# A change to a kernel

A Trainium2 kernel in raw Bass. Each change is traced through the code before it is run; then its result is given, and at the end why.

## The inputs

From the reference program:

~~~python
kernel_name = 'mk_xattn_ffn_d1_seqx_r8_e0f634'
~~~

The reference program's inputs, by name, type and shape:

~~~text
x: float32 [128, 64, 128]
ctx_1024: float32 [128, 64, 128]
mask_BxS2_bf0: bool [128, 64]
L0_xattn_Wq: float32 [128, 1024]
L0_xattn_Wk: float32 [128, 1024]
L0_xattn_Wv: float32 [128, 1024]
L0_xattn_Wo: float32 [1024, 128]
L0_xattn_bo: float32 [128]
L0_ffn_w_gate: float32 [512, 128]
L0_ffn_w_up: float32 [512, 128]
L0_ffn_w_down: float32 [128, 512]
~~~

## The kernel

This version passes the check below.

~~~python
import math
from contextlib import ExitStack
import numpy as np
import concourse.bass as bass
from concourse import mybir
F32 = mybir.dt.float32
F32R = mybir.dt.float32r
BF16 = mybir.dt.bfloat16
U8 = mybir.dt.uint8
ALU = mybir.AluOpType
ACT = mybir.ActivationFunctionType
AX = mybir.AxisListType.X
P = 128
FLT_MAX = float(np.finfo(np.float32).max)
ROUND = 1.5 * 2.0**23
EPS_LN = 1e-5
EPS_Q = 1e-5
QMAX = 127.0
def build(nc, x, ctx, mask, wq, wk, wv, wo, bo, w_gate, w_up, w_down, ident, causal, chooser, out):
    B, S, D = x.shape
    INNER = wq.shape[1]
    DH = 64
    H = INNER // DH
    HP = H // 2
    F = w_gate.shape[0]
    FB = F // P
    PAIRS = B * S // P
    GP = 4
    GROUPS = PAIRS // GP
    BODY = 2 * GP
    BODIES = PAIRS // BODY
    BANK = 512
    SCALE = DH ** -0.5
    assert D == P and 2 * S == P and H == 16 and PAIRS % BODY == 0 and F == BANK
    tok = lambda a: a.rearrange("b s d -> (b s) d").rearrange("(g q p) d -> g p q d", q=GP, p=P)
    x_g, ctx_g, out_g = tok(x), tok(ctx), tok(out)
    with ExitStack() as es:
        sb = lambda name, shape, dt=F32: es.enter_context(nc.sbuf_tensor(name, shape, dt))
        sem = lambda name: es.enter_context(nc.semaphore(name))
        ps = lambda name, n: es.enter_context(nc.psum_tensor(name, [P, n * BANK], F32))
        ps_s = ps("ps_s", 2)
        ps_kv = ps("ps_kv", 2)
        ps_a = ps("ps_a", 1)
        ps_b = ps("ps_b", 1)
        ps_g = ps("ps_g", 1)
        ps_u = ps("ps_u", 1)
        id_sb = sb("id_sb", [P, P])
        causal_sb = sb("causal_sb", [P, S])
        bo_sb = sb("bo_sb", [P, D])
        m_hi = sb("m_hi", [P, 2, HP, D], F32R)
        m_lo = sb("m_lo", [P, 2, HP, D], F32R)
        n_sb = sb("n_sb", [P, 2, HP, D])
        wg_t = sb("wg_t", [P, F], BF16)
        wu_t = sb("wu_t", [P, F], BF16)
        wd_t = sb("wd_t", [P, FB, D], BF16)
        ws = sb("ws", [P, 3])
        ws_rec = sb("ws_rec", [P, 3])
        ws_half = sb("ws_half", [P, 1])
        neg_half = sb("neg_half", [P, 1])
        neg_round = sb("neg_round", [P, 1])
        bias_sb = sb("bias_sb", [P, PAIRS, S])
        ctx_in = [sb(f"ctx_in{i}", [P, GP, D]) for i in range(2)]
        x_in = [sb(f"x_in{i}", [P, GP, D]) for i in range(2)]
        x_res = [sb(f"x_res{i}", [P, GP, D]) for i in range(2)]
        xn = [sb(f"xn{i}", [P, GP, D]) for i in range(2)]
        ctx_t = [sb(f"ctx_t{i}", [P, GP * P]) for i in range(2)]
        xn_t = [sb(f"xn_t{i}", [P, GP * P]) for i in range(2)]
        ct_hi = sb("ct_hi", [P, GP * P], F32R)
        ct_lo = sb("ct_lo", [P, GP * P], F32R)
        kp = [sb(f"kp{i}", [P, H, GP * P]) for i in range(2)]
        x1 = [sb(f"x1_{i}", [P, GP, D]) for i in range(2)]
        vp = [sb(f"vp{i}", [P, 2, HP, D]) for i in range(2)]
        prob = [sb(f"prob{i}", [P, H, S]) for i in range(2)]
        prob_t = sb("prob_t", [P, HP, P])
        row_max = [sb(f"row_max{i}", [P, H]) for i in range(2)]
        row_sum = sb("row_sum", [P, H])
        row_rec = [sb(f"row_rec{i}", [P, H]) for i in range(2)]
        st1, mv1, ve1, rs1 = sb("st1", [P, 6]), sb("mv1", [P, 2]), sb("ve1", [P, 1]), sb("rs1", [P, 1])
        st2, mv2, ve2, rs2 = sb("st2", [P, 6]), sb("mv2", [P, 2]), sb("ve2", [P, 1]), sb("rs2", [P, 1])
        xn2 = sb("xn2", [P, D])
        xq = sb("xq", [P, D])
        xq_t = sb("xq_t", [P, P], BF16)
        amax2, clip2, qs2 = sb("amax2", [P, 1]), sb("clip2", [P, 1]), sb("qs2", [P, 1])
        g_half = sb("g_half", [P, 4])
        h_scale = sb("h_scale", [P, 4])
        o_scale = sb("o_scale", [P, 4])
        tanh_sb = sb("tanh_sb", [P, F])
        gated = sb("gated", [P, F])
        hid = sb("hid", [P, F])
        hid_q = sb("hid_q", [P, F])
        hid_t = sb("hid_t", [P, FB, P], BF16)
        amax3, clip3, rec3, qs3 = (sb(n, [P, 1]) for n in ("amax3", "clip3", "rec3", "qs3"))
        scratch = kp[1][:, :, :].rearrange("p a b -> p (a b)")
        cut = lambda i, n=1024: scratch[:, i * 1024:i * 1024 + n]
        w_raw = [cut(0), cut(1), cut(2)]
        w_t = [cut(3 + i).rearrange("p (a d) -> p a d", d=D) for i in range(3)]
        wo_sb = cut(6).rearrange("p (a d) -> p a d", d=D)
        f_raw = kp[0][:, :, :].rearrange("p a b -> p (a b)")[:, 0:3 * F].rearrange("p (w f) -> p w f", w=3)
        tern = [hid, hid_q, gated]
        ones_sb = xn2
        f_sum = row_sum
        mask_u8 = sb("mask_u8", [2, PAIRS * S], U8)
        mask_bf = sb("mask_bf", [2, PAIRS * S], BF16)
        choose_f = sb("choose_f", [2, P])
        choose = sb("choose", [2, P], BF16)
        wqkv_in, wo_in, ffn_in, id_in, mask_in, small_in = (sem(n) for n in (
            "wqkv_in", "wo_in", "ffn_in", "id_in", "mask_in", "small_in"))
        ctx_loaded = [sem(f"ctx_loaded{i}") for i in range(2)]
        x_loaded = [sem(f"x_loaded{i}") for i in range(2)]
        xres_loaded = [sem(f"xres_loaded{i}") for i in range(2)]
        stored = [sem(f"stored{i}") for i in range(2)]
        const_set, absum_done, mean_ready, mean_done, tern_step = (sem(n) for n in (
            "const_set", "absum_done", "mean_ready", "mean_done", "tern_step"))
        wt_ready, wt_act, wt_dve, tern_t, tern_evac = (sem(n) for n in (
            "wt_ready", "wt_act", "wt_dve", "tern_t", "tern_evac"))
        m_ready, m_hi_done, m_lo_done, n_ready, n_done = (sem(n) for n in (
            "m_ready", "m_hi_done", "m_lo_done", "n_ready", "n_done"))
        mask_step, maskrow_ready, bias_done = sem("mask_step"), sem("maskrow_ready"), sem("bias_done")
        ctxt_ready, xnt_ready, k_ready, v_ready, scores_ready = (sem(n) for n in (
            "ctxt_ready", "xnt_ready", "k_ready", "v_ready", "scores_ready"))
        pt_ready, attn_ready, xqt_ready, gate_ready, up_ready, ht_ready, down_ready = (sem(n) for n in (
            "pt_ready", "attn_ready", "xqt_ready", "gate_ready", "up_ready", "ht_ready", "down_ready"))
        ctxt_evac, xnt_evac, k_evac, v_evac, pt_evac, xqt_evac, ht_evac, exp_done, tanh_done = (sem(n) for n in (
            "ctxt_evac", "xnt_evac", "k_evac", "v_evac", "pt_evac", "xqt_evac", "ht_evac", "exp_done", "tanh_done"))
        ctlo_ready, biased, max_done, sum_step, ln1_step, xn_ready = (sem(n) for n in (
            "ctlo_ready", "biased", "max_done", "sum_step", "ln1_step", "xn_ready"))
        x1_done, ln2_step, xq_ready, h_step, hq_ready, x2_done = (sem(n) for n in (
            "x1_done", "ln2_step", "xq_ready", "h_step", "hq_ready", "x2_done"))
        shifted, normed, rstd1_done, rstd2_done, xres_ready = (sem(n) for n in (
            "shifted", "normed", "rstd1_done", "rstd2_done", "xres_ready"))
        LN1_STEPS, LN2_STEPS, H_STEPS = 3, 9, 7
        def live(it, c, back=0):
            return not isinstance(it, int) or 0 <= BODY * it + c - back < PAIRS
        def group_ahead(it, c, n):
            return not isinstance(it, int) or 2 * it + c // GP + n < GROUPS
        def slots(eng, slot, tail):
            for c in range(BODY):
                slot(0, c)
            with eng.Fori(1, BODIES - 1) as it:
                for c in range(BODY):
                    slot(it, c)
            for c in range(BODY + tail):
                slot(BODIES - 1, c)
        block = es.enter_context(nc.Block())
        @block.sync
        def _(sp):
            sp.dma_start(id_sb[:], ident).then_inc(id_in, 16)
            for w, dst in zip((wq, wk, wv), w_raw):
                sp.dma_start(dst, w).then_inc(wqkv_in, 16)
            for w, t in enumerate((w_gate, w_up)):
                sp.dma_start(f_raw[:, w, :].rearrange("p (a d) -> p a d", d=D),
                             t.rearrange("(a p) d -> p a d", p=P)).then_inc(ffn_in, 16)
            sp.dma_start(f_raw[:, 2, :], w_down).then_inc(ffn_in, 16)
            sp.dma_start(wo_sb, wo.rearrange("(a p) e -> p a e", p=P)).then_inc(wo_in, 16)
            for g in range(2):
                sp.dma_start(x_in[g][:], x_g[g]).then_inc(x_loaded[g], 16)
                sp.dma_start(ctx_in[g][:], ctx_g[g]).then_inc(ctx_loaded[g], 16)
            sp.dma_start(mask_u8[:, :].rearrange("b (p j) -> b p j", j=S),
                         mask.rearrange("(p b) j -> b p j", b=2)).then_inc(mask_in, 16)
            sp.dma_start(causal_sb[:], causal).then_inc(small_in, 16)
            sp.dma_start(choose_f[:], chooser).then_inc(small_in, 16)
            sp.dma_start(bo_sb[:], bo.rearrange("(o d) -> o d", o=1).broadcast_to([P, D])).then_inc(small_in, 16)
            sp.dma_start(x_res[0][:], x_g[0]).then_inc(xres_loaded[0], 16)
            def group(it, par):
                g = 2 * it + par
                dyn = lambda v, k: v[g + k] if isinstance(it, int) else v[bass.ds(g + k, 1)].rearrange(
                    "o p q d -> (o p) q d")
                if group_ahead(it, par * GP, 2):
                    sp.wait_ge(xn_ready, GP * g + GP)
                    sp.dma_start(x_in[par][:], dyn(x_g, 2)).then_inc(x_loaded[par], 16)
                    sp.wait_ge(ctxt_ready, g + 1)
                    sp.dma_start(ctx_in[par][:], dyn(ctx_g, 2)).then_inc(ctx_loaded[par], 16)
                if group_ahead(it, par * GP, 1):
                    if not isinstance(it, int) or g:
                        sp.wait_ge(x1_done, GP * g)
                    sp.dma_start(x_res[1 - par][:], dyn(x_g, 1)).then_inc(xres_loaded[1 - par], 16)
                if not isinstance(it, int) or g:
                    sp.wait_ge(x2_done, GP * g)
                    sp.dma_start(dyn(out_g, -1), x1[1 - par][:]).then_inc(stored[1 - par], 16)
            for par in range(2):
                group(0, par)
            with sp.Fori(1, BODIES - 1) as it:
                for par in range(2):
                    group(it, par)
            for par in range(2):
                group(BODIES - 1, par)
            sp.wait_ge(x2_done, PAIRS)
            sp.dma_start(out_g[GROUPS - 1], x1[1][:]).then_inc(stored[1], 16)
            for i in range(2):
                sp.wait_ge(stored[i], 16 * BODIES)
        @block.tensor
        def _(pe):
            mm = nc.tensor.matmul
            banks = [ps_s[:, 0:BANK], ps_s[:, BANK:], ps_kv[:, 0:BANK], ps_kv[:, BANK:],
                     ps_a[:, :], ps_b[:, :], ps_g[:, :], ps_u[:, :]]
            pe.wait_ge(id_in, 16)
            pe.wait_ge(wqkv_in, 48)
            for w in range(3):
                for half in range(2):
                    for k in range(4):
                        a = 4 * half + k
                        t = nc.tensor.transpose(banks[2 * w + half][:, k * P:(k + 1) * P],
                                                w_raw[w][:, a * P:(a + 1) * P], id_sb[:])
                    t.then_inc(wt_ready, 1)
            pe.wait_ge(absum_done, 3)
            pe.wait_ge(const_set, 3)
            mm(ps_g[:, 0:3], ones_sb[:], f_sum[:, 0:3], start=True, stop=True).then_inc(mean_ready, 1)
            for w in range(3):
                pe.wait_ge(tern_step, 3 * w + 3)
                if w == 0:
                    pe.wait_ge(mean_done, 1)
                if w == 2:
                    pe.wait_ge(tern_evac, 1)
                dst = (ps_g, ps_u, ps_g)[w]
                for k in range(4):
                    t = nc.tensor.transpose(dst[:, k * P:(k + 1) * P], tern[w][:, k * P:(k + 1) * P], id_sb[:])
                t.then_inc(tern_t, 1)
            pe.wait_ge(wt_act, 3)
            pe.wait_ge(wt_dve, 3)
            for par in range(2):
                r = slice(DH * par, DH * par + DH)
                for half in range(2):
                    for k in range(4):
                        a = 4 * half + k
                        t = mm(banks[2 * par + half][:, k * P:(k + 1) * P], w_t[1][r, a, :], w_t[0][r, a, :],
                               start=True, stop=True)
                    t.then_inc(m_ready, 1)
            pe.wait_ge(wo_in, 16)
            pe.wait_ge(tern_evac, 3)
            for par in range(2):
                r = slice(DH * par, DH * par + DH)
                for half in range(2):
                    for k in range(4):
                        a = 4 * half + k
                        t = mm(banks[4 + 2 * par + half][:, k * P:(k + 1) * P], w_t[2][r, a, :], wo_sb[r, a, :],
                               start=True, stop=True)
                    t.then_inc(n_ready, 1)
            pe.wait_ge(mask_step, 2)
            for k in range(8):
                if k < 4:
                    pe.wait_ge(m_lo_done, k + 1)
                else:
                    pe.wait_ge(n_done, k - 3)
                mm(banks[k], choose[:], mask_bf[:, k * BANK:(k + 1) * BANK],
                   start=True, stop=True).then_inc(maskrow_ready, 1)
            def transpose_group(par):
                for src, dst, done in ((ctx_in, ps_b, ctxt_ready), (xn, ps_a, xnt_ready)):
                    for k in range(GP):
                        t = nc.tensor.transpose(dst[:, k * P:(k + 1) * P], src[par][:, k, :], id_sb[:])
                    t.then_inc(done, 1)
            def k_unit(h, bank):
                dst = ps_kv[:, bank * BANK:(bank + 1) * BANK]
                hi, lo = m_hi[:, h % 2, h // 2, :], m_lo[:, h % 2, h // 2, :]
                mm(dst, hi, ct_hi[:], start=True, stop=False)
                mm(dst, hi, ct_lo[:], start=False, stop=False)
                mm(dst, lo, ct_hi[:], start=False, stop=True).then_inc(k_ready, 1)
            pe.wait_ge(bias_done, 8)
            pe.wait_ge(ctx_loaded[0], 16)
            pe.wait_ge(xn_ready, GP)
            transpose_group(0)
            pe.wait_ge(ctxt_evac, 2)
            pe.wait_ge(ctlo_ready, 1)
            for h in range(H):
                if h >= 2:
                    pe.wait_ge(k_evac, h - 1)
                k_unit(h, h % 2)
            pe.wait_ge(ctx_loaded[1], 16)
            pe.wait_ge(xn_ready, 2 * GP)
            pe.wait_ge(xnt_evac, 1)
            transpose_group(1)
            def slot(it, c):
                s = BODY * it + c
                g, q, par = 2 * it + c // GP, c % GP, c // GP % 2
                def v_unit(u):
                    b, half = u // 2, u % 2
                    if live(it, c, 1) or u:
                        pe.wait_ge(v_evac, 4 * s + u)
                    for h2 in range(2):
                        t = mm(ps_kv[h2 * S:(h2 + 1) * S, 0:BANK],
                               ctx_t[par][:, q * P + b * S:q * P + b * S + S],
                               n_sb[:, h2, 4 * half:4 * half + 4, :].rearrange("p a e -> p (a e)"),
                               start=True, stop=True)
                    t.then_inc(v_ready, 1)
                def v_and_k(units):
                    for u in units:
                        if live(it, c):
                            v_unit(u)
                            if group_ahead(it, c, 1):
                                if q == 0 and u == 0:
                                    pe.wait_ge(ctlo_ready, g + 2)
                                pe.wait_ge(k_evac, 16 + 4 * s + u)
                                k_unit(4 * q + u, 1)
                if live(it, c):
                    if q == 0:
                        pe.wait_ge(k_evac, 16 * g + 16)
                        pe.wait_ge(xnt_evac, g + 1)
                    if live(it, c, 1):
                        pe.wait_ge(biased, s)
                    for half in range(2):
                        for b in range(2):
                            cols = slice(q * P + b * S, q * P + b * S + S)
                            t = mm(ps_s[b * S:(b + 1) * S, half * BANK:(half + 1) * BANK], xn_t[par][:, cols],
                                   kp[par][:, half * 8:half * 8 + 8, cols], start=True, stop=True)
                    t.then_inc(scores_ready, 1)
                if live(it, c, 2):
                    if live(it, c, 3):
                        pe.wait_ge(h_step, H_STEPS * (s - 3) + 2)
                    pe.wait_ge(xq_ready, s - 1)
                    nc.tensor.transpose(ps_u[:, 0:P], xq[:], id_sb[:]).then_inc(xqt_ready, 1)
                if live(it, c) and q == 0 and group_ahead(it, c, 1):
                    pe.wait_ge(ctxt_evac, 2 * g + 4)
                    pe.wait_ge(xnt_evac, g + 2)
                if live(it, c, 3):
                    pe.wait_ge(hq_ready, s - 2)
                    for k in range(FB):
                        t = nc.tensor.transpose(ps_b[:, k * P:(k + 1) * P], hid_q[:, k * P:(k + 1) * P], id_sb[:])
                    t.then_inc(ht_ready, 1)
                def prob_transposes(half, dst):
                    for k in range(4):
                        a = 4 * half + k
                        t = nc.tensor.transpose(
                            dst[:, k * P:(k + 1) * P],
                            prob[(c - 1) % 2][:, 2 * a:2 * a + 2, :].rearrange("p h j -> p (h j)"), id_sb[:])
                    t.then_inc(pt_ready, 1)
                if live(it, c, 1):
                    pe.wait_ge(normed, s)
                    if live(it, c, 2):
                        pe.wait_ge(x1_done, s - 1)
                    prob_transposes(0, ps_a)
                if live(it, c, 3):
                    pe.wait_ge(ht_evac, s - 2)
                    for k in range(FB):
                        t = mm(ps_g[:, 0:D], hid_t[:, k, :], wd_t[:, k, :], start=(k == 0), stop=(k == FB - 1))
                    t.then_inc(down_ready, 1)
                if live(it, c, 1):
                    prob_transposes(1, ps_b)
                v_and_k((0, 1))
                if live(it, c, 1):
                    pe.wait_ge(pt_evac, 2 * s)
                    pe.wait_ge(v_evac, 4 * s)
                    for a in range(HP):
                        for b in range(2):
                            t = mm(ps_a[b * S:(b + 1) * S, 0:D], prob_t[:, a, b * S:(b + 1) * S],
                                   vp[(c - 1) % 2][:, b, a, :], start=(a == 0), stop=(a == HP - 1))
                    t.then_inc(attn_ready, 1)
                if live(it, c, 2):
                    pe.wait_ge(xqt_evac, s - 1)
                    if live(it, c, 3):
                        pe.wait_ge(x2_done, s - 2)
                    mm(ps_g[:, :], xq_t[:], wg_t[:], start=True, stop=True).then_inc(gate_ready, 1)
                    mm(ps_u[:, :], xq_t[:], wu_t[:], start=True, stop=True).then_inc(up_ready, 1)
                v_and_k((2, 3))
                if live(it, c) and q == GP - 1 and group_ahead(it, c, 2):
                    pe.wait_ge(ctx_loaded[par], 16 * (it + 2))
                    pe.wait_ge(xn_ready, GP * g + 3 * GP)
                    pe.wait_ge(x1_done, s)
                    transpose_group(par)
            slots(pe, slot, 4 - 1)
        @block.scalar
        def _(act):
            copy = lambda dst, src, **kw: nc.scalar.activation(dst, src, ACT.Copy, **kw)
            banks = [ps_s[:, 0:BANK], ps_s[:, BANK:], ps_kv[:, 0:BANK], ps_kv[:, BANK:],
                     ps_a[:, :], ps_b[:, :], ps_g[:, :], ps_u[:, :]]
            flat = lambda t: t.rearrange("p a d -> p (a d)")
            for w in range(3):
                act.wait_ge(wt_ready, 2 * w + 1)
                copy(flat(w_t[w][:, 0:4, :]), banks[2 * w]).then_inc(wt_act, 1)
            for w, dst in enumerate((wg_t[:, :], wu_t[:, :], flat(wd_t[:, :, :]))):
                act.wait_ge(tern_t, w + 1)
                copy(dst, (ps_g, ps_u, ps_g)[w][:, :]).then_inc(tern_evac, 1)
            for k in range(4):
                act.wait_ge(m_ready, k + 1)
                copy(flat(m_hi[:, k // 2, 4 * (k % 2):4 * (k % 2) + 4, :]), banks[k], scale=SCALE).then_inc(m_hi_done, 1)
            for k in range(4):
                act.wait_ge(n_ready, k + 1)
                copy(flat(n_sb[:, k // 2, 4 * (k % 2):4 * (k % 2) + 4, :]), banks[4 + k]).then_inc(n_done, 1)
            def take_group(par, g):
                act.wait_ge(ctxt_ready, g + 1)
                copy(ctx_t[par][:], ps_b[:, :]).then_inc(ctxt_evac, 1)
                copy(ct_hi[:], ps_b[:, :]).then_inc(ctxt_evac, 1)
                act.wait_ge(xnt_ready, g + 1)
                copy(xn_t[par][:], ps_a[:, :]).then_inc(xnt_evac, 1)
            def take_k(par, h, n, bank):
                act.wait_ge(k_ready, n)
                copy(kp[par][:, h, :], ps_kv[:, bank * BANK:(bank + 1) * BANK]).then_inc(k_evac, 1)
            take_group(0, 0)
            for h in range(H):
                take_k(0, h, h + 1, h % 2)
            take_group(1, 1)
            def slot(it, c):
                s = BODY * it + c
                g, q, par = 2 * it + c // GP, c % GP, c // GP % 2
                def v_and_k(units):
                    for u in units:
                        if live(it, c):
                            b, half = u // 2, u % 2
                            act.wait_ge(v_ready, 4 * s + u + 1)
                            copy(flat(vp[c % 2][:, b, 4 * half:4 * half + 4, :]), ps_kv[:, 0:BANK]).then_inc(v_evac, 1)
                            if group_ahead(it, c, 1):
                                take_k(1 - par, 4 * q + u, 16 + 4 * s + u + 1, 1)
                if live(it, c, 2):
                    act.wait_ge(xqt_ready, s - 1)
                    nc.scalar.activation(xq_t[:], ps_u[:, 0:P], ACT.Identity, bias=neg_round[:]).then_inc(xqt_evac, 1)
                if live(it, c, 3):
                    act.wait_ge(ht_ready, s - 2)
                    nc.scalar.activation(flat(hid_t[:, :, :]), ps_b[:, :], ACT.Identity,
                                         bias=neg_round[:]).then_inc(ht_evac, 1)
                if live(it, c, 1):
                    for half, src in enumerate((ps_a, ps_b)):
                        act.wait_ge(pt_ready, 2 * s - 1 + half)
                        copy(flat(prob_t[:, 4 * half:4 * half + 4, :]), src[:, :]).then_inc(pt_evac, 1)
                v_and_k((0, 1))
                if live(it, c):
                    act.wait_ge(shifted, s + 1)
                    nc.scalar.activation(prob[c % 2][:], prob[c % 2][:], ACT.Exp).then_inc(exp_done, 1)
                if live(it, c, 2):
                    act.wait_ge(gate_ready, s - 1)
                    act.wait_ge(ln2_step, LN2_STEPS * (s - 1))
                    nc.scalar.activation(tanh_sb[:], ps_g[:, :], ACT.Tanh,
                                         scale=g_half[:, (c - 2) % 4:(c - 2) % 4 + 1]).then_inc(tanh_done, 1)
                v_and_k((2, 3))
                if live(it, c) and q == GP - 1 and group_ahead(it, c, 2):
                    take_group(par, g + 2)
            slots(act, slot, 3)
        @block.vector
        def _(dve):
            v = nc.vector
            v.memset(ones_sb[:], 1.0).then_inc(const_set, 1)
            v.memset(neg_half[:], -0.5).then_inc(const_set, 1)
            v.memset(neg_round[:], -ROUND).then_inc(const_set, 1)
            dve.wait_ge(ffn_in, 48)
            for w in range(3):
                v.tensor_reduce(f_sum[:, w:w + 1], f_raw[:, w, :], AX, ALU.add,
                                apply_absolute_value=True).then_inc(absum_done, 1)
            banks = [ps_s[:, 0:BANK], ps_s[:, BANK:], ps_kv[:, 0:BANK], ps_kv[:, BANK:],
                     ps_a[:, :], ps_b[:, :], ps_g[:, :], ps_u[:, :]]
            flat = lambda t: t.rearrange("p a d -> p (a d)")
            for w in range(3):
                dve.wait_ge(wt_ready, 2 * w + 2)
                v.tensor_copy(flat(w_t[w][:, 4:8, :]), banks[2 * w + 1]).then_inc(wt_dve, 1)
            dve.wait_ge(mean_ready, 1)
            v.tensor_scalar(ws[:], ps_g[:, 0:3], 1.0 / (F * D), EPS_Q, ALU.mult, ALU.max).then_inc(mean_done, 1)
            dve.wait_ge(mean_done, 1)
            v.reciprocal(ws_rec[:], ws[:]).then_inc(mean_done, 1)
            v.tensor_scalar(ws_half[:], ws[:, 0:1], 0.5, None, ALU.mult).then_inc(mean_done, 1)
            dve.wait_ge(mean_done, 3)
            for w in range(3):
                v.tensor_scalar(tern[w][:], f_raw[:, w, :], ws_rec[:, w:w + 1], ROUND,
                                ALU.mult, ALU.add).then_inc(tern_step, 1)
                dve.wait_ge(tern_step, 3 * w + 1)
                v.tensor_scalar(tern[w][:], tern[w][:], ROUND, 1.0, ALU.subtract, ALU.min).then_inc(tern_step, 1)
                dve.wait_ge(tern_step, 3 * w + 2)
                v.tensor_scalar(tern[w][:], tern[w][:], -1.0, None, ALU.max).then_inc(tern_step, 1)
            dve.wait_ge(mask_in, 16)
            dve.wait_ge(small_in, 48)
            v.tensor_copy(mask_bf[:], mask_u8[:]).then_inc(mask_step, 1)
            v.tensor_copy(choose[:], choose_f[:]).then_inc(mask_step, 1)
            for k in range(4):
                dve.wait_ge(m_hi_done, k + 1)
                v.scalar_tensor_tensor(flat(m_lo[:, k // 2, 4 * (k % 2):4 * (k % 2) + 4, :]), banks[k], SCALE,
                                       flat(m_hi[:, k // 2, 4 * (k % 2):4 * (k % 2) + 4, :]).bitcast(F32),
                                       ALU.mult, ALU.subtract).then_inc(m_lo_done, 1)
            def ln1_stats(par, q, t, first):
                if first is not None:
                    dve.wait_ge(x_loaded[par], first)
                v.bn_stats(st1[:], x_in[par][:, q, :]).then_inc(ln1_step, 1)
            def ln1_aggregate(t):
                v.bn_aggr(mv1[:], st1[:]).then_inc(ln1_step, 1)
                dve.wait_ge(ln1_step, LN1_STEPS * t + 2)
                v.tensor_scalar(ve1[:], mv1[:, 1:2], EPS_LN, None, ALU.add).then_inc(ln1_step, 1)
            def ln1_apply(par, q, t):
                dve.wait_ge(rstd1_done, t + 1)
                v.tensor_scalar(xn[par][:, q, :], x_in[par][:, q, :], mv1[:, 0:1], rs1[:],
                                ALU.subtract, ALU.mult).then_inc(xn_ready, 1)
            def split_ctx(par, g):
                dve.wait_ge(ctxt_evac, 2 * g + 2)
                v.tensor_tensor(ct_lo[:], ctx_t[par][:], ct_hi[:].bitcast(F32), ALU.subtract).then_inc(ctlo_ready, 1)
            for t in range(GP):
                ln1_stats(0, t, t, 16 if t == 0 else None)
                dve.wait_ge(ln1_step, LN1_STEPS * t + 1)
                ln1_aggregate(t)
                ln1_apply(0, t, t)
            for k in range(8):
                dve.wait_ge(maskrow_ready, k + 1)
                n = BANK // S
                v.scalar_tensor_tensor(bias_sb[:, k * n:(k + 1) * n, :],
                                       banks[k].rearrange("p (n j) -> p n j", j=S), -FLT_MAX,
                                       causal_sb[:].rearrange("p (o j) -> p o j", o=1).broadcast_to([P, n, S]),
                                       ALU.mult, ALU.min).then_inc(bias_done, 1)
            split_ctx(0, 0)
            for t in range(GP, 2 * GP):
                ln1_stats(1, t - GP, t, 16 if t == GP else None)
                dve.wait_ge(ln1_step, LN1_STEPS * t + 1)
                ln1_aggregate(t)
                ln1_apply(1, t - GP, t)
            def slot(it, c):
                s = BODY * it + c
                g, q, par = 2 * it + c // GP, c % GP, c // GP % 2
                if live(it, c):
                    dve.wait_ge(scores_ready, s + 1)
                    pair_bias = bias_sb[:, s:s + 1, :] if isinstance(it, int) else bias_sb[:, bass.ds(s, 1), :]
                    v.tensor_tensor(prob[c % 2][:], ps_s[:, :].rearrange("p (h j) -> p h j", j=S),
                                    pair_bias.broadcast_to([P, H, S]), ALU.add).then_inc(biased, 1)
                    dve.wait_ge(biased, s + 1)
                    v.tensor_reduce(row_max[c % 2][:], prob[c % 2][:], AX, ALU.max).then_inc(max_done, 1)
                if live(it, c, 3):
                    dve.wait_ge(h_step, H_STEPS * (s - 2))
                    dve.wait_ge(down_ready, s - 2)
                    d = (c - 3) % BODY
                    o = x1[d // GP][:, d % GP, :]
                    v.scalar_tensor_tensor(o, ps_g[:, 0:D], o_scale[:, d % 4:d % 4 + 1], o,
                                           ALU.mult, ALU.add).then_inc(x2_done, 1)
                if live(it, c) and q == 0 and group_ahead(it, c, 1):
                    split_ctx(1 - par, g + 1)
                if live(it, c) and group_ahead(it, c, 2):
                    ln1_stats(par, q, s + BODY, 16 * (it + 2) if q == 0 else None)
                    dve.wait_ge(ln1_step, LN1_STEPS * (s + BODY) + 1)
                if live(it, c):
                    dve.wait_ge(exp_done, s + 1)
                    v.tensor_reduce(row_sum[:], prob[c % 2][:], AX, ALU.add).then_inc(sum_step, 1)
                    if group_ahead(it, c, 2):
                        ln1_aggregate(s + BODY)
                    dve.wait_ge(sum_step, 2 * s + 1)
                    v.reciprocal(row_rec[c % 2][:], row_sum[:]).then_inc(sum_step, 1)
                norm, ffn = live(it, c, 1), live(it, c, 2)
                d = (c - 1) % BODY
                kn, kf = d % 4, (c - 2) % 4
                n, f = LN2_STEPS * (s - 1), H_STEPS * (s - 2)
                x1_d = x1[d // GP][:, kn, :]
                if norm:
                    if kn == 0:
                        if isinstance(it, int):
                            gd = (s - 1) // GP
                            dve.wait_ge(xres_ready, gd + 1)
                            if gd >= 2:
                                dve.wait_ge(stored[gd % 2], 16 * (gd // 2))
                        else:
                            dve.wait_ge(xres_ready, 2 * it + d // GP + 1)
                            dve.wait_ge(stored[d // GP], 16 * it)
                    dve.wait_ge(attn_ready, s)
                    v.tensor_tensor(x1_d, ps_a[:, 0:D], x_res[d // GP][:, kn, :], ALU.add).then_inc(x1_done, 1)
                    dve.wait_ge(x1_done, s)
                    v.bn_stats(st2[:], x1_d).then_inc(ln2_step, 1)
                    dve.wait_ge(ln2_step, n + 1)
                if ffn:
                    dve.wait_ge(tanh_done, s - 1)
                    v.scalar_tensor_tensor(gated[:], tanh_sb[:], 1.0, ps_g[:, :], ALU.add, ALU.mult).then_inc(h_step, 1)
                if norm:
                    v.bn_aggr(mv2[:], st2[:]).then_inc(ln2_step, 1)
                    dve.wait_ge(ln2_step, n + 2)
                    v.tensor_scalar(ve2[:], mv2[:, 1:2], EPS_LN, None, ALU.add).then_inc(ln2_step, 1)
                if ffn:
                    dve.wait_ge(h_step, f + 1)
                    dve.wait_ge(up_ready, s - 1)
                    v.tensor_tensor(hid[:], gated[:], ps_u[:, :], ALU.mult).then_inc(h_step, 1)
                if norm:
                    dve.wait_ge(rstd2_done, s)
                    v.tensor_scalar(xn2[:], x1_d, mv2[:, 0:1], rs2[:], ALU.subtract, ALU.mult).then_inc(ln2_step, 1)
                if ffn:
                    dve.wait_ge(h_step, f + 2)
                    v.tensor_reduce(amax3[:], hid[:], AX, ALU.max, apply_absolute_value=True).then_inc(h_step, 1)
                if norm:
                    dve.wait_ge(ln2_step, n + 4)
                    v.tensor_reduce(amax2[:], xn2[:], AX, ALU.max, apply_absolute_value=True).then_inc(ln2_step, 1)
                if ffn:
                    dve.wait_ge(h_step, f + 3)
                    v.tensor_scalar(clip3[:], amax3[:], h_scale[:, kf:kf + 1], EPS_Q, ALU.mult, ALU.max).then_inc(h_step, 1)
                if norm:
                    dve.wait_ge(ln2_step, n + 5)
                    v.tensor_scalar(clip2[:], amax2[:], EPS_Q, 1.0 / QMAX, ALU.max, ALU.mult).then_inc(ln2_step, 1)
                if ffn:
                    dve.wait_ge(h_step, f + 4)
                    v.reciprocal(rec3[:], clip3[:]).then_inc(h_step, 1)
                if norm:
                    dve.wait_ge(ln2_step, n + 6)
                    v.reciprocal(qs2[:], clip2[:]).then_inc(ln2_step, 1)
                if ffn:
                    dve.wait_ge(h_step, f + 5)
                    v.tensor_scalar(qs3[:], rec3[:], h_scale[:, kf:kf + 1], QMAX, ALU.mult, ALU.mult).then_inc(h_step, 1)
                if norm:
                    v.tensor_scalar(g_half[:, kn:kn + 1], clip2[:], ws_half[:], None, ALU.mult).then_inc(ln2_step, 1)
                    dve.wait_ge(ln2_step, n + 7)
                    if ffn:
                        dve.wait_ge(xqt_ready, s - 1)
                    v.tensor_scalar(xq[:], xn2[:], qs2[:], ROUND, ALU.mult, ALU.add).then_inc(xq_ready, 1)
                if ffn:
                    dve.wait_ge(h_step, f + 6)
                    if live(it, c, 3):
                        dve.wait_ge(ht_ready, s - 2)
                    v.tensor_scalar(hid_q[:], hid[:], qs3[:], ROUND, ALU.mult, ALU.add).then_inc(hq_ready, 1)
                    v.tensor_scalar(o_scale[:, kf:kf + 1], clip3[:], ws[:, 2:3], 1.0 / QMAX,
                                    ALU.mult, ALU.mult).then_inc(h_step, 1)
                if norm:
                    dve.wait_ge(ln2_step, n + 8)
                    v.tensor_scalar(h_scale[:, kn:kn + 1], g_half[:, kn:kn + 1], clip2[:], ws[:, 1:2],
                                    ALU.mult, ALU.mult).then_inc(ln2_step, 1)
                if live(it, c) and group_ahead(it, c, 2):
                    ln1_apply(par, q, s + BODY)
            slots(dve, slot, 3)
        @block.gpsimd
        def _(pool):
            p = nc.gpsimd
            def rstd(dst, src, done):
                p.tensor_tensor(dst[:], src[:], neg_half[:], ALU.pow).then_inc(done, 1)
            def residual(par, g, loaded):
                pool.wait_ge(xres_loaded[par], loaded)
                p.tensor_tensor(x_res[par][:], x_res[par][:],
                                bo_sb[:].rearrange("p (o d) -> p o d", o=1).broadcast_to([P, GP, D]),
                                ALU.add).then_inc(xres_ready, 1)
            pool.wait_ge(const_set, 3)
            for t in range(2 * GP):
                pool.wait_ge(ln1_step, LN1_STEPS * (t + 1))
                rstd(rs1, ve1, rstd1_done)
            pool.wait_ge(small_in, 48)
            def slot(it, c):
                s = BODY * it + c
                q, par = c % GP, c // GP % 2
                rows = lambda t: t[:].rearrange("p (h o) -> p h o", o=1).broadcast_to([P, H, S])
                if live(it, c) and q == 0:
                    residual(par, 2 * it + par, 16 * (it + 1))
                if live(it, c):
                    pool.wait_ge(max_done, s + 1)
                    p.tensor_tensor(prob[c % 2][:], prob[c % 2][:], rows(row_max[c % 2]),
                                    ALU.subtract).then_inc(shifted, 1)
                if live(it, c) and group_ahead(it, c, 2):
                    pool.wait_ge(ln1_step, LN1_STEPS * (s + BODY + 1))
                    rstd(rs1, ve1, rstd1_done)
                if live(it, c):
                    pool.wait_ge(sum_step, 2 * s + 2)
                    p.tensor_tensor(prob[c % 2][:], prob[c % 2][:], rows(row_rec[c % 2]),
                                    ALU.mult).then_inc(normed, 1)
                if live(it, c, 1):
                    pool.wait_ge(ln2_step, LN2_STEPS * (s - 1) + 3)
                    rstd(rs2, ve2, rstd2_done)
            slots(pool, slot, 3)
_INS = ["x", "ctx_1024", "mask_BxS2_bf0", "L0_xattn_Wq", "L0_xattn_Wk", "L0_xattn_Wv", "L0_xattn_Wo",
        "L0_xattn_bo", "L0_ffn_w_gate", "L0_ffn_w_up", "L0_ffn_w_down"]
def kernel(**inputs):
    import concourse.bacc as bacc
    from concourse.bass_utils import run_bass_kernel_spmd
    nc = bacc.Bacc("TRN2", target_bir_lowering=False, num_devices=1)
    arrays, args = {}, []
    for name in _INS:
        a = np.ascontiguousarray(inputs[name])
        arrays[f"in_{name}"] = a
    S = inputs["x"].shape[1]
    i, j = np.arange(P)[:, None] % S, np.arange(S)[None, :]
    arrays["c_ident"] = np.eye(P, dtype=np.float32)
    arrays["c_causal"] = np.where(j > i, -FLT_MAX, 0.0).astype(np.float32)
    arrays["c_chooser"] = (np.arange(P)[None, :] // S == np.arange(2)[:, None]).astype(np.float32)
    for name, a in arrays.items():
        args.append(nc.dram_tensor(name, a.shape, mybir.dt.from_np(a.dtype), kind="ExternalInput").ap())
    out = nc.dram_tensor("out", inputs["x"].shape, F32, kind="ExternalOutput").ap()
    build(nc, *args, out)
    r = run_bass_kernel_spmd(nc, [arrays], core_ids=[0])
    return r.results[0]["out"]
~~~

## The check

Each version is built for the chip and then run in the instruction-level simulator with its race detector on. The run must end, and the outputs must be finite and agree with the reference within bounds. A version can fail by a data race, a semaphore race, a deadlock, NaN or inf, wrong values, a read of memory that it has not written, or a refusal by the build. The simulator fills memory that was never written with NaN and refuses most reads of bytes that still belong to an earlier tile.

## Change 1, to the kernel above

~~~diff
--- before.py
+++ after.py
@@ -327,28 +327,33 @@
                     if live(it, c, 2):
                         pe.wait_ge(x1_done, s - 1)
                     prob_transposes(0, ps_a)
+                if live(it, c, 2):
+                    pe.wait_ge(xqt_evac, s - 1)
+                    mm(ps_g[:, :], xq_t[:], wg_t[:], start=True, stop=True).then_inc(gate_ready, 1)
+                    mm(ps_u[:, :], xq_t[:], wu_t[:], start=True, stop=True).then_inc(up_ready, 1)
+                if live(it, c, 1):
+                    if live(it, c, 3):
+                        pe.wait_ge(ht_evac, s - 2)
+                    prob_transposes(1, ps_b)
+                v_and_k((0,))
                 if live(it, c, 3):
                     pe.wait_ge(ht_evac, s - 2)
+                    if live(it, c, 1):
+                        pe.wait_ge(pt_evac, 2 * s - 1)
                     for k in range(FB):
-                        t = mm(ps_g[:, 0:D], hid_t[:, k, :], wd_t[:, k, :], start=(k == 0), stop=(k == FB - 1))
+                        t = mm(ps_a[:, D:2 * D], hid_t[:, k, :], wd_t[:, k, :], start=(k == 0), stop=(k == FB - 1))
                     t.then_inc(down_ready, 1)
-                if live(it, c, 1):
-                    prob_transposes(1, ps_b)
-                v_and_k((0, 1))
+                v_and_k((1,))
                 if live(it, c, 1):
                     pe.wait_ge(pt_evac, 2 * s)
                     pe.wait_ge(v_evac, 4 * s)
+                    if live(it, c, 3):
+                        pe.wait_ge(x2_done, s - 2)
                     for a in range(HP):
                         for b in range(2):
                             t = mm(ps_a[b * S:(b + 1) * S, 0:D], prob_t[:, a, b * S:(b + 1) * S],
                                    vp[(c - 1) % 2][:, b, a, :], start=(a == 0), stop=(a == HP - 1))
                     t.then_inc(attn_ready, 1)
-                if live(it, c, 2):
-                    pe.wait_ge(xqt_evac, s - 1)
-                    if live(it, c, 3):
-                        pe.wait_ge(x2_done, s - 2)
-                    mm(ps_g[:, :], xq_t[:], wg_t[:], start=True, stop=True).then_inc(gate_ready, 1)
-                    mm(ps_u[:, :], xq_t[:], wu_t[:], start=True, stop=True).then_inc(up_ready, 1)
                 v_and_k((2, 3))
                 if live(it, c) and q == GP - 1 and group_ahead(it, c, 2):
                     pe.wait_ge(ctx_loaded[par], 16 * (it + 2))
@@ -390,14 +395,14 @@
             def slot(it, c):
                 s = BODY * it + c
                 g, q, par = 2 * it + c // GP, c % GP, c // GP % 2
-                def v_and_k(units):
-                    for u in units:
-                        if live(it, c):
-                            b, half = u // 2, u % 2
-                            act.wait_ge(v_ready, 4 * s + u + 1)
-                            copy(flat(vp[c % 2][:, b, 4 * half:4 * half + 4, :]), ps_kv[:, 0:BANK]).then_inc(v_evac, 1)
-                            if group_ahead(it, c, 1):
-                                take_k(1 - par, 4 * q + u, 16 + 4 * s + u + 1, 1)
+                def take_v(u):
+                    if live(it, c):
+                        b, half = u // 2, u % 2
+                        act.wait_ge(v_ready, 4 * s + u + 1)
+                        copy(flat(vp[c % 2][:, b, 4 * half:4 * half + 4, :]), ps_kv[:, 0:BANK]).then_inc(v_evac, 1)
+                def take_k_quarter(u):
+                    if live(it, c) and group_ahead(it, c, 1):
+                        take_k(1 - par, 4 * q + u, 16 + 4 * s + u + 1, 1)
                 if live(it, c, 2):
                     act.wait_ge(xqt_ready, s - 1)
                     nc.scalar.activation(xq_t[:], ps_u[:, 0:P], ACT.Identity, bias=neg_round[:]).then_inc(xqt_evac, 1)
@@ -409,16 +414,21 @@
                     for half, src in enumerate((ps_a, ps_b)):
                         act.wait_ge(pt_ready, 2 * s - 1 + half)
                         copy(flat(prob_t[:, 4 * half:4 * half + 4, :]), src[:, :]).then_inc(pt_evac, 1)
-                v_and_k((0, 1))
-                if live(it, c):
-                    act.wait_ge(shifted, s + 1)
-                    nc.scalar.activation(prob[c % 2][:], prob[c % 2][:], ACT.Exp).then_inc(exp_done, 1)
                 if live(it, c, 2):
                     act.wait_ge(gate_ready, s - 1)
                     act.wait_ge(ln2_step, LN2_STEPS * (s - 1))
                     nc.scalar.activation(tanh_sb[:], ps_g[:, :], ACT.Tanh,
                                          scale=g_half[:, (c - 2) % 4:(c - 2) % 4 + 1]).then_inc(tanh_done, 1)
-                v_and_k((2, 3))
+                take_v(0)
+                take_k_quarter(0)
+                take_v(1)
+                if live(it, c):
+                    act.wait_ge(shifted, s + 1)
+                    nc.scalar.activation(prob[c % 2][:], prob[c % 2][:], ACT.Exp).then_inc(exp_done, 1)
+                take_k_quarter(1)
+                for u in (2, 3):
+                    take_v(u)
+                    take_k_quarter(u)
                 if live(it, c) and q == GP - 1 and group_ahead(it, c, 2):
                     take_group(par, g + 2)
             slots(act, slot, 3)
@@ -503,31 +513,54 @@
                                     pair_bias.broadcast_to([P, H, S]), ALU.add).then_inc(biased, 1)
                     dve.wait_ge(biased, s + 1)
                     v.tensor_reduce(row_max[c % 2][:], prob[c % 2][:], AX, ALU.max).then_inc(max_done, 1)
+                if live(it, c) and q == 0 and group_ahead(it, c, 1):
+                    split_ctx(1 - par, g + 1)
+                ffn, ahead = live(it, c, 2), live(it, c) and group_ahead(it, c, 2)
+                kf, f = (c - 2) % 4, H_STEPS * (s - 2)
+                if ahead:
+                    ln1_stats(par, q, s + BODY, 16 * (it + 2) if q == 0 else None)
+                    dve.wait_ge(ln1_step, LN1_STEPS * (s + BODY) + 1)
+                if ffn:
+                    dve.wait_ge(tanh_done, s - 1)
+                    v.scalar_tensor_tensor(gated[:], tanh_sb[:], 1.0, ps_g[:, :], ALU.add, ALU.mult).then_inc(h_step, 1)
+                if ahead:
+                    ln1_aggregate(s + BODY)
+                if ffn:
+                    dve.wait_ge(h_step, f + 1)
+                    dve.wait_ge(up_ready, s - 1)
+                    v.tensor_tensor(hid[:], gated[:], ps_u[:, :], ALU.mult).then_inc(h_step, 1)
                 if live(it, c, 3):
                     dve.wait_ge(h_step, H_STEPS * (s - 2))
                     dve.wait_ge(down_ready, s - 2)
                     d = (c - 3) % BODY
                     o = x1[d // GP][:, d % GP, :]
-                    v.scalar_tensor_tensor(o, ps_g[:, 0:D], o_scale[:, d % 4:d % 4 + 1], o,
+                    v.scalar_tensor_tensor(o, ps_a[:, D:2 * D], o_scale[:, d % 4:d % 4 + 1], o,
                                            ALU.mult, ALU.add).then_inc(x2_done, 1)
-                if live(it, c) and q == 0 and group_ahead(it, c, 1):
-                    split_ctx(1 - par, g + 1)
-                if live(it, c) and group_ahead(it, c, 2):
-                    ln1_stats(par, q, s + BODY, 16 * (it + 2) if q == 0 else None)
-                    dve.wait_ge(ln1_step, LN1_STEPS * (s + BODY) + 1)
+                if ffn:
+                    dve.wait_ge(h_step, f + 2)
+                    v.tensor_reduce(amax3[:], hid[:], AX, ALU.max, apply_absolute_value=True).then_inc(h_step, 1)
+                    dve.wait_ge(h_step, f + 3)
+                    v.tensor_scalar(clip3[:], amax3[:], h_scale[:, kf:kf + 1], EPS_Q, ALU.mult, ALU.max).then_inc(h_step, 1)
+                    dve.wait_ge(h_step, f + 4)
+                    v.reciprocal(rec3[:], clip3[:]).then_inc(h_step, 1)
+                    dve.wait_ge(h_step, f + 5)
+                    v.tensor_scalar(qs3[:], rec3[:], h_scale[:, kf:kf + 1], QMAX, ALU.mult, ALU.mult).then_inc(h_step, 1)
+                if ahead:
+                    ln1_apply(par, q, s + BODY)
+                if ffn:
+                    dve.wait_ge(h_step, f + 6)
+                    if live(it, c, 3):
+                        dve.wait_ge(ht_ready, s - 2)
+                    v.tensor_scalar(hid_q[:], hid[:], qs3[:], ROUND, ALU.mult, ALU.add).then_inc(hq_ready, 1)
                 if live(it, c):
                     dve.wait_ge(exp_done, s + 1)
                     v.tensor_reduce(row_sum[:], prob[c % 2][:], AX, ALU.add).then_inc(sum_step, 1)
-                    if group_ahead(it, c, 2):
-                        ln1_aggregate(s + BODY)
                     dve.wait_ge(sum_step, 2 * s + 1)
                     v.reciprocal(row_rec[c % 2][:], row_sum[:]).then_inc(sum_step, 1)
-                norm, ffn = live(it, c, 1), live(it, c, 2)
-                d = (c - 1) % BODY
-                kn, kf = d % 4, (c - 2) % 4
-                n, f = LN2_STEPS * (s - 1), H_STEPS * (s - 2)
-                x1_d = x1[d // GP][:, kn, :]
-                if norm:
+                if live(it, c, 1):
+                    d = (c - 1) % BODY
+                    kn, n = d % 4, LN2_STEPS * (s - 1)
+                    x1_d = x1[d // GP][:, kn, :]
                     if kn == 0:
                         if isinstance(it, int):
                             gd = (s - 1) // GP
@@ -543,59 +576,28 @@
                     v.bn_stats(st2[:], x1_d).then_inc(ln2_step, 1)
                     dve.wait_ge(ln2_step, n + 1)
                 if ffn:
-                    dve.wait_ge(tanh_done, s - 1)
-                    v.scalar_tensor_tensor(gated[:], tanh_sb[:], 1.0, ps_g[:, :], ALU.add, ALU.mult).then_inc(h_step, 1)
-                if norm:
+                    v.tensor_scalar(o_scale[:, kf:kf + 1], clip3[:], ws[:, 2:3], 1.0 / QMAX,
+                                    ALU.mult, ALU.mult).then_inc(h_step, 1)
+                if live(it, c, 1):
                     v.bn_aggr(mv2[:], st2[:]).then_inc(ln2_step, 1)
                     dve.wait_ge(ln2_step, n + 2)
                     v.tensor_scalar(ve2[:], mv2[:, 1:2], EPS_LN, None, ALU.add).then_inc(ln2_step, 1)
-                if ffn:
-                    dve.wait_ge(h_step, f + 1)
-                    dve.wait_ge(up_ready, s - 1)
-                    v.tensor_tensor(hid[:], gated[:], ps_u[:, :], ALU.mult).then_inc(h_step, 1)
-                if norm:
                     dve.wait_ge(rstd2_done, s)
                     v.tensor_scalar(xn2[:], x1_d, mv2[:, 0:1], rs2[:], ALU.subtract, ALU.mult).then_inc(ln2_step, 1)
-                if ffn:
-                    dve.wait_ge(h_step, f + 2)
-                    v.tensor_reduce(amax3[:], hid[:], AX, ALU.max, apply_absolute_value=True).then_inc(h_step, 1)
-                if norm:
                     dve.wait_ge(ln2_step, n + 4)
                     v.tensor_reduce(amax2[:], xn2[:], AX, ALU.max, apply_absolute_value=True).then_inc(ln2_step, 1)
-                if ffn:
-                    dve.wait_ge(h_step, f + 3)
-                    v.tensor_scalar(clip3[:], amax3[:], h_scale[:, kf:kf + 1], EPS_Q, ALU.mult, ALU.max).then_inc(h_step, 1)
-                if norm:
                     dve.wait_ge(ln2_step, n + 5)
                     v.tensor_scalar(clip2[:], amax2[:], EPS_Q, 1.0 / QMAX, ALU.max, ALU.mult).then_inc(ln2_step, 1)
-                if ffn:
-                    dve.wait_ge(h_step, f + 4)
-                    v.reciprocal(rec3[:], clip3[:]).then_inc(h_step, 1)
-                if norm:
                     dve.wait_ge(ln2_step, n + 6)
                     v.reciprocal(qs2[:], clip2[:]).then_inc(ln2_step, 1)
-                if ffn:
-                    dve.wait_ge(h_step, f + 5)
-                    v.tensor_scalar(qs3[:], rec3[:], h_scale[:, kf:kf + 1], QMAX, ALU.mult, ALU.mult).then_inc(h_step, 1)
-                if norm:
                     v.tensor_scalar(g_half[:, kn:kn + 1], clip2[:], ws_half[:], None, ALU.mult).then_inc(ln2_step, 1)
                     dve.wait_ge(ln2_step, n + 7)
                     if ffn:
                         dve.wait_ge(xqt_ready, s - 1)
                     v.tensor_scalar(xq[:], xn2[:], qs2[:], ROUND, ALU.mult, ALU.add).then_inc(xq_ready, 1)
-                if ffn:
-                    dve.wait_ge(h_step, f + 6)
-                    if live(it, c, 3):
-                        dve.wait_ge(ht_ready, s - 2)
-                    v.tensor_scalar(hid_q[:], hid[:], qs3[:], ROUND, ALU.mult, ALU.add).then_inc(hq_ready, 1)
-                    v.tensor_scalar(o_scale[:, kf:kf + 1], clip3[:], ws[:, 2:3], 1.0 / QMAX,
-                                    ALU.mult, ALU.mult).then_inc(h_step, 1)
-                if norm:
                     dve.wait_ge(ln2_step, n + 8)
                     v.tensor_scalar(h_scale[:, kn:kn + 1], g_half[:, kn:kn + 1], clip2[:], ws[:, 1:2],
                                     ALU.mult, ALU.mult).then_inc(ln2_step, 1)
-                if live(it, c) and group_ahead(it, c, 2):
-                    ln1_apply(par, q, s + BODY)
             slots(dve, slot, 3)
         @block.gpsimd
         def _(pool):
~~~

### Trace

1. The hunks in order.
 - PE: gate/up matmuls (`ps_g`, `ps_u`) move ahead of `prob_transposes(1, ps_b)`, which gains a `ht_evac` wait. V/K unit 0 goes before the down projection. Down moves from `ps_g[:, 0:D]` to `ps_a[:, D:2 * D]` with a `pt_evac` wait. Attn gains an `x2_done` wait.
 - ACT: `v_and_k` splits into `take_v` and `take_k_quarter`; Tanh comes before V 0, and Exp lies between V 1 and K 1.
 - DVE: `split_ctx`, LN1 and the FFN chain move ahead of row sums; x2 reads `ps_a[:, D:2 * D]`; `o_scale` follows `bn_stats`.

2. Does gate overwrite a live `ps_g`? In slot s, PE has passed `h_step >= 7(s-3)+2`. Slot s-1 starts from f=7(s-3), so count f+1 is its `gated` read of `ps_g` and f+2 its `hid` read of `ps_u`. At s=3 the wait is 2. At s=2 it is absent, but `bias_done >= 8` covers the setup readers. Down no longer uses `ps_g`. Up also follows `xqt_evac >= s-1`, so the transpose in `ps_u` has been taken.

3. `ps_a` in a middle slot, s=10. Prob transposes need `x1_done >= 9`, so the old attention output has been read. The old down output was covered in slot 9 by `x2_done >= 7` before attn. Down then waits `pt_evac >= 19`: eighteen come from slots 1..9 and the nineteenth is slot 10's half 0, which leaves `ps_a` free. Attn waits `x2_done >= 8`, the count that slot 10's x2 raises. DVE's read and PE's attn write therefore do not meet in one bank.

4. Accumulation bits. The Trainium skill (PSUM page) states that a first matmul clears the bits of its whole bank in the quadrants written, without clearing data. Down closes its four-step group before attn opens. Attn uses disjoint partition halves and starts after x2 has read columns D:2D. Each 128-column fp32 output is 512 bytes inside the 2048-byte bank, so nothing is lost.

5. The edges. Slots 1 and 2 have no down, and their guards omit its waits. Slot PAIRS still has attn with `x2_done >= PAIRS-2`. In slot PAIRS+1 there is no attn and no `pt_evac` wait: could down collide with the x1 read of slot PAIRS, now that `hid_q` precedes that read? The xq transpose first waits `xq_ready >= PAIRS`. That increment follows x1 through the `x1_done` and `ln2_step` waits, so the read is over.

6. In slot PAIRS+2, down rewrites `ps_a[:, D:2 * D]` with no direct wait for slot PAIRS+1's x2. PE first waits `hq_ready >= PAIRS`. In slot PAIRS+1, DVE issues x2, then `amax3` through `qs3`, waits for `h_step >= f + 6`, and then issues `hid_q`. The skill's TensorE page calls the ACT and DVE queues strict FIFO, and its VectorE page says the next op does not start until the pipe empties. The VectorE warning concerns a read after a write with no semaphore. Here an earlier read is followed by later instructions and a completion increment, so the x2 read has ended.

7. Can the new `x2_done` wait close a cycle? PE before it: gate needs `xqt_evac`, ACT's first operation; prob half 1 needs `ht_evac`, ACT's second; V 0 and K 0 need counts 4s and 16+4s from the previous slot. Down needs ACT's first prob copy. DVE before x2: Tanh needs gate, already issued, and `ln2_step >= 9(s-1)` from slot s-1; `hid` needs up, already issued. Down precedes V 1. No edge returns to attn.

8. K 0 at q=0 needs `ctlo_ready >= g+2`. If DVE stood at x2 first, that would deadlock, because down follows K 0. The new DVE order places `split_ctx` before x2 and before the Tanh wait. Its own wait, `ctxt_evac >= 2g+4`, is met by the previous group's final ACT work. Closed by that position.

9. ACT and V/K. PE emits V0, K0, down, V1, K1, V2, K2, V3, K3. ACT takes V0, K0, V1, Exp, K1 and the rest in the same order, so the counts 4s+u+1 and 16+4s+u+1 match. Exp waits `shifted`, which needs slot s's max and Pool's earlier work; neither needs K 1. PE's V2 needs V1 evacuated, which precedes Exp. Rewriting `vp[c % 2]` follows `v_ready`, raised after the prior slot's attn.

10. Could `ps_b` be overwritten early? Up to slot PAIRS+1, head transposes follow the previous slot's `pt_evac` or, at q=0, `ctxt_evac`; in slot PAIRS+2 they follow the previous slot's `ht_evac` wait. Half 1 now waits `ht_evac >= s-2` itself. `transpose_group` on q=3 follows `pt_evac >= 2s`, `x1_done >= s` and `x2_done >= s-2`, covering both banks.

11. DVE counts. `h_step` still rises seven times: gated, hid, amax3, clip3, rec3, qs3, `o_scale`. x2 waits 7(s-2), the completion of the previous slot's `o_scale`; the two new increments before x2 only raise the count further. `clip3` reads `h_scale` from slot s-1, ordered through `tanh_done`, since ACT waited nine LN2 steps. `o_scale` follows the f+6 wait, so `clip3` is complete. LN2 keeps nine steps.

12. LN1: stats, aggregate and apply stay in order, with the 3t+1, 3t+2 and `rstd1_done` waits. Pool shifts before its LN1 rstd and needs row sums only afterwards, so the earlier apply does not block. `xn[par]` is overwritten after `scores_ready`, which follows the group's PE transposes. `ct_lo` has the same protection.

13. SP: DVE's wait for x at q=0 needs SP past `x2_done >= 4(g-1)`, reached in slot 4g-2. Stores still follow `x2_done`, and no load that this slot waits for depends on this slot's x2.

14. The balance favours a clean run. The riskiest access is down into `ps_a` beside attention. It is closed by `pe.wait_ge(pt_evac, 2 * s - 1)` and `pe.wait_ge(x2_done, s - 2)`, and in the tail by `xq_ready` and `hq_ready`. The small remaining doubt is the tail order of step 6. The forecast is a pass.

Verdict before the run: it passes the check (chance of passing: 88 in 100).

### Result

The version passed the check.

## Why change 1 passed

A near version deadlocked:

~~~text
DeadlockException: Deadlock detected!
simulate(): machine quiescent with 35 timeline(s) still parked — deadlock:
  core 0 I-2701: parked on SemWait { wait: SyncWait { sync_type: semaphore, id: 134, ant_name: Some("k_ready"), wait_mode: sem_ge_imm, wait_value: Some(33), wait_reg: None }, receive_overhead_ns: 8 }
  core 0 I-3803: parked on SemWait { wait: SyncWait { sync_type: semaphore, id: 143, ant_name: Some("down_ready"), wait_mode: sem_ge_imm, wait_value: Some(2), wait_reg: None }, receive_overhead_ns: 7 }
[cut]
~~~

From that version to this one:

~~~diff
--- before.py
+++ after.py
@@ -514,4 +514,6 @@
                     dve.wait_ge(biased, s + 1)
                     v.tensor_reduce(row_max[c % 2][:], prob[c % 2][:], AX, ALU.max).then_inc(max_done, 1)
+                if live(it, c) and q == 0 and group_ahead(it, c, 1):
+                    split_ctx(1 - par, g + 1)
                 ffn, ahead = live(it, c, 2), live(it, c) and group_ahead(it, c, 2)
                 kf, f = (c - 2) % 4, H_STEPS * (s - 2)
@@ -551,6 +553,4 @@
                         dve.wait_ge(ht_ready, s - 2)
                     v.tensor_scalar(hid_q[:], hid[:], qs3[:], ROUND, ALU.mult, ALU.add).then_inc(hq_ready, 1)
-                if live(it, c) and q == 0 and group_ahead(it, c, 1):
-                    split_ctx(1 - par, g + 1)
                 if live(it, c):
                     dve.wait_ge(exp_done, s + 1)
~~~

The easiest place to break was the first slot of a group. On PE, unit 0's K matmuls wait `pe.wait_ge(ctlo_ready, g + 2)`, and the down projection now follows them. DVE's x2 waits `dve.wait_ge(down_ready, s - 2)`. So `split_ctx(1 - par, g + 1)`, which raises `ctlo_ready`, must precede x2 on DVE. This version issues it right after the row max.

The near version issued it after `hid_q`, behind x2. At s=4, q=0, g=1, PE needs `ctlo_ready >= 3`. ACT's `take_k` count is 16+16+0+1 = 33, the printed `k_ready` value. DVE's x2 count is 4-2 = 2, the printed `down_ready` value. That closes the cycle: x2 waits for down, down for K 0, K 0 for the split, and the split for x2. PE's own wait is not among the printed lines, so that link is likely. Slot 0 escapes because no x2 is live there.

The kernel before the change also had x2 ahead of `split_ctx`. It was safe because PE issued down before `v_and_k((0, 1))`. The deciding rule comes from the code: each queue passes its waits in program order.

The trace in hindsight. The forecast was right. Step 8 decided it: it named the cycle that the near version then showed, and the line position that removes it. Step 3 closes the bank sharing, with 2·10-1 = 19 and 10-2 = 8 recounted. Step 11's seven `h_step` and nine LN2 increments also recount correctly.

One detail of step 1 is false: `split_ctx` and `ln1_stats` already stood ahead of the row sums before the change, and what is new is that they now also precede x2. Step 6 leaves out a qualification: the VectorE page adds that a next op that is not held starts earlier, so its pipe-empty sentence alone does not prove the tail order. The x2 read is still followed on the FIFO queue by several operations chained by waits. The pass settles that doubt for the race detector only; the chip was not run.

To carry over. When a matmul group moves behind a unit that waits on another engine, check that the engine issues the operation raising that semaphore before its own wait for the moved group, at the first slot where both are live (here s=4).
